# A change to a kernel

A Trainium2 kernel in raw Bass. Each change is traced through the code before it is run; then its result is given, and at the end why.

## The inputs

The reference program's inputs, by name, type and shape:

~~~text
x: float32 [128, 64, 128]
ctx_1024: float32 [128, 64, 128]
mask_BxS2_ik0: int32 [128, 64]
mask_BxSxS2_bf1: bool [128, 64, 64]
L0_xattn_Wq: float32 [128, 128]
L0_xattn_bq: float32 [128]
L0_xattn_Wk: float32 [128, 128]
L0_xattn_bk: float32 [128]
L0_xattn_Wv: float32 [128, 128]
L0_xattn_bv: float32 [128]
L0_xattn_Wo: float32 [128, 128]
L0_xattn_bo: float32 [128]
L0_ffn_Wr: float32 [128, 16]
L0_ffn_br: float32 [16]
L0_ffn_W1: float32 [16, 128, 256]
L0_ffn_b1: float32 [16, 256]
L0_ffn_W2: float32 [16, 256, 128]
L0_ffn_b2: float32 [16, 128]
L1_xattn_Wq: float32 [128, 128]
L1_xattn_Wkv: float32 [128, 256]
L1_xattn_Wo: float32 [128, 128]
L1_ffn_up: float32 [8, 256, 128]
L1_ffn_gate: float32 [8, 256, 128]
L1_ffn_down: float32 [8, 128, 256]
L1_ffn_router: float32 [8, 128]
L1_ffn_w_up_s: float32 [256, 128]
L1_ffn_w_gate_s: float32 [256, 128]
L1_ffn_w_down_s: float32 [128, 256]
~~~

## The kernel

This version passes the check below. Parts that the changes do not touch are left out, as marked.

~~~python
from contextlib import ExitStack
import concourse.bass as bass
from concourse import mybir
F32 = mybir.dt.float32
BF16 = mybir.dt.bfloat16
I32 = mybir.dt.int32
U32 = mybir.dt.uint32
U8 = mybir.dt.uint8
ALU = mybir.AluOpType
ACT = mybir.ActivationFunctionType
AX = mybir.AxisListType
P = 128
B, S, C = 128, 64, 128
TILES = B * S // P
GROUPS = TILES // 2
GT = 2 * P
# ... lines 17 to 19 left out
H0, D0 = 16, 8
PAIRS = H0 // 2
STRIPS = 4
# ... lines 23 to 26 left out
SLOT = 2 * P
LEAD = 2
FINAL_ROW = 2 * C + 16
X_CHUNKS = 4
def needed(count):
    return not isinstance(count, int) or count > 0
def settle(eng, passed):
    eng.sem_inc(passed, 1)
def within(t, n):
    return not isinstance(t, int) or 0 <= t < n
def rounds(eng, body, n, first=1, last=1, start=0):
    for i in range(start, start + first):
        body(i)
    with eng.Fori(start + first, n - last) as i:
        body(i)
    for i in range(n - last, n):
        body(i)
def opening(nc, A, R):
    n = TILES // X_CHUNKS
    with ExitStack() as ctx:
        sem = lambda name: R.semaphore(nc, "op_" + name)
        R.x_loaded = [sem(f"x{c}") for c in range(X_CHUNKS)]
        w_loaded, made, own_ready, st_done = sem("w_loaded"), sem("made"), sem("own_ready"), sem("st_done")
        spread_ready, bias_done, sharp_made = sem("spread_ready"), sem("bias_done"), sem("sharp_made")
        R.later_loaded = sem("later_loaded")
# ... lines 52 to 56 left out
        first = [(R.w0[n][:, :], A["a0_" + n]) for n in ("wk", "wq", "wv", "wo")]
        first += [(R.bv[:, :], A["a0_bv"]), (R.bq[:, :], A["a0_bq"]), (R.bk[:, :], A["a0_bk"]), (R.pad_i[:, :], A["pad"])]
        first += [(R.bo[:, u, :], A["a0_bo"].partition_broadcast(P)) for u in range(2)]
        later = [(R.w1[n][:, :], A["a1_" + n]) for n in ("wq", "wk", "wv", "wo")]
        for tag, (wr, br) in R.router.items():
            later += [(wr[:, :], A[tag + "_wr"]), (br[:, :], A[tag + "_br"].partition_broadcast(P))]
        R.later = len(later)
        @block.sync
        def _(sp):
            for c in range(X_CHUNKS):
                tiles = slice(c * n, (c + 1) * n)
# ... lines 68 to 80 left out
        def _(pool):
# ... lines 82 to 85 left out
            chained(2, pool.affine_select(out=R.ident[:, :], in_=R.ident[:, :], compare_op=ALU.not_equal, fill=1.0,
                                          base=0, pattern=[[-1, P]], channel_multiplier=1))
# ... lines 88 to 93 left out
            for s in range(STRIPS):
                rows = slice(s * P // STRIPS, (s + 1) * P // STRIPS)
                for c in range(2):
                    first_row = c * P // STRIPS
                    chained(9 + 4 * s + 2 * c, pool.affine_select(
                        out=R.causal[rows, c, :], in_=R.causal[rows, c, :], compare_op=ALU.is_ge, fill=BIG,
                        base=first_row, pattern=[[-1, S]], channel_multiplier=1))
                    chained(10 + 4 * s + 2 * c, pool.affine_select(
                        out=R.pick[rows, c, :], in_=R.pick[rows, c, :], compare_op=ALU.not_equal, fill=1.0,
                        base=first_row, pattern=[[-1, S]], channel_multiplier=1))
            chained(25, pool.iota(R.count[:, :], pattern=[[1, R.count.shape[1]]], base=0, channel_multiplier=0))
            chained(26, pool.memset(R.vx0[:, :, :, :, :, :], 0.0))
            for h in range(2):
                rows = slice(h * S, (h + 1) * S)
# ... lines 108 to 133 left out
class Deviations:
    def __init__(self, nc, ctx, R, tag, first, last):
        sem = lambda name: R.semaphore(nc, f"{tag}_{name}")
        self.R, self.tiles = R, slice(first, last)
        self.half = ctx.enter_context(nc.sbuf_tensor(tag + "_half", [P, last - first], F32))
        self.link, self.var_done, self.sd_done, self.ready = sem("link"), sem("var_done"), sem("sd_done"), sem("rstd_ready")
    def first_half(self, dve):
        R, half, link, t = self.R, self.half, self.link, self.tiles
        mean = lambda k: R.stats[:, t, 3 * k + 1]
        m2 = lambda k: R.stats[:, t, 3 * k + 2]
        dve.tensor_tensor(R.mean[:, t], mean(0), mean(1), ALU.add).then_inc(link, 1)
        dve.tensor_tensor(half[:, :], mean(0), mean(1), ALU.subtract).then_inc(link, 1)
        dve.tensor_tensor(R.rstd[:, t], m2(0), m2(1), ALU.add).then_inc(link, 1)
        dve.wait_ge(link, 3)
        dve.tensor_scalar(R.mean[:, t], R.mean[:, t], 0.5, None, ALU.mult).then_inc(link, 1)
        dve.tensor_tensor(half[:, :], half[:, :], half[:, :], ALU.mult).then_inc(link, 1)
        dve.tensor_scalar(R.rstd[:, t], R.rstd[:, t], 1.0 / C, None, ALU.mult).then_inc(link, 1)
        dve.wait_ge(link, 6)
        dve.scalar_tensor_tensor(R.rstd[:, t], half[:, :], 0.25, R.rstd[:, t], ALU.mult, ALU.add).then_inc(self.var_done, 1)
    def second_half(self, dve):
        R, t = self.R, self.tiles
        dve.wait_ge(self.sd_done, 1)
        dve.reciprocal(R.rstd[:, t], R.rstd[:, t]).then_inc(self.ready, 1)
        dve.wait_ge(self.ready, 1)
    def on_scalar(self, act):
        t = self.tiles
        act.wait_ge(self.var_done, 1)
# ... lines 161 to 167 stand in the diff
    RANKS = {i + 2: c for i, c in CHOOSES.items()}
    LAST = NG + LATE + 1
    assert FIRST[-1] == NT
    def place(G):
        return slice(2 * G - max(f for f in FIRST if f <= 2 * G), 2 * G + 2 - max(f for f in FIRST if f <= 2 * G))
    def passes(body, first=0, last=LAST):
        for i in range(first, last + 1):
            body(i // 2, i % 2, i // 2)
    with ExitStack() as ctx:
        sb = lambda name, shape, dt=F32: ctx.enter_context(nc.sbuf_tensor("a0_" + name, shape, dt))
        ps = lambda name, shape: ctx.enter_context(nc.psum_tensor("a0_" + name, shape, F32))
        sem = lambda name: R.semaphore(nc, "a0_" + name)
        x_sb, ident, w = R.x, R.ident, R.w0
        ctxT = sb("ctxT", [P, 2, GT])
        xn, xnT = sb("xn", [P, 2, C]), sb("xnT", [P, GT])
        qx, kx = sb("qx", [P, 2, GT]), sb("kx", [P, 2, PER, GT])
        vx = R.vx0
        mx, rec = sb("mx", [P, 2, H0]), sb("rec", [P, 2, H0])
        pr = sb("pr", [P, 2, H0, S])
        prT = sb("prT", [P, 2, PAIRS, P])
        ao, aoT = sb("ao", [P, 2, H0, D0]), sb("aoT", [P, GT])
        K = Ranks(nc, ctx, A, R, N, max(CHUNKS))
        DEV = Deviations(nc, ctx, R, "n0b", TILES // X_CHUNKS, TILES)
# ... lines 191 to 197 stand in the diff
        ps_o = ps("ps_o", [P, 512])
# ... lines 199 to 205 stand in the diff
        st0_done, slots_done, table_ready = sem("st0_done"), sem("slots_done"), sem("table_ready")
        xn_ready, xb_done, xk_done, xnT_ready, kx_ready = (sem(n) for n in ("xn_ready", "xb_done", "xk_done", "xnT_ready", "kx_ready"))
        qv_done, qv_ready = sem("qv_done"), sem("qv_ready")
        s_done, mx_done, d_ready, p_ready = sem("s_done"), sem("mx_done"), sem("d_ready"), sem("p_ready")
        t_done, t_evac, o_done = sem("t_done"), sem("t_evac"), sem("o_done")
# ... lines 211 to 217 stand in the diff
            def load(G, g):
                if needed(G - 1):
                    sp.wait_ge(qv_done, G - 1)
                sp.dma_start(ctxT[:, g, :], A["ctxT"][:, bass.ds(GT * G, GT)]).then_inc(loaded[g], 16)
            def body(i):
                for g in range(2):
                    load(2 * i + g, g)
            rounds(sp, body, NG // 2, last=0)
            K.load_weights(sp, shared=False)
            sp.wait_ge(R.later_loaded, 16 * R.later)
# ... lines 228 to 230 left out
        def _(pool):
            def bias(G):
                pool.wait_ge(xn_ready, 2 * G + 2)
                settle(pool, passed)
                pool.tensor_tensor(x_sb[:, bass.ds(2 * G, 2), :], x_sb[:, bass.ds(2 * G, 2), :], R.bo[:, :, :], ALU.add).then_inc(xb_done, 1)
            def inverse(D):
                pool.wait_ge(ag_done, D + 1)
                settle(pool, passed)
                pool.tensor_scalar(var[:, :], mv[:, :, 1], EPS, None, ALU.add).then_inc(var_ready, 1)
# ... lines 240 to 251 stand in the diff
            for h in range(2):
                pool.memset(R.vx1[h * S:(h + 1) * S, :, :, P + h], 1.0).then_inc(ones_made, 1)
            pool.wait_ge(ones_made, 4)
            pool.affine_select(out=R.earlier[:, :], in_=R.ones[:, :], compare_op=ALU.is_gt, fill=0.0,
                               base=0, pattern=[[1, P]], channel_multiplier=-1).then_inc(earlier_made, 1)
            pool.wait_ge(earlier_made, 1)
            pool.memset(R.kx1[:, :, :, :], 0.0).then_inc(earlier_made, 1)
            pool.wait_ge(earlier_made, 2)
# ... lines 260 to 263 left out
            def body(p, k, low):
                i = 2 * p + k
                if within(i + 2, NG):
# ... lines 267 to 283 stand in the diff
        @block.vector
        def _(dve):
            def norm(G):
                if needed(G):
                    dve.wait_ge(xk_done, G)
                for u in range(2):
                    dve.tensor_scalar(xn[:, u, :], x_sb[:, 2 * G + u, :], R.mean[:, bass.ds(2 * G + u, 1)], R.rstd[:, bass.ds(2 * G + u, 1)],
                                      ALU.subtract, ALU.mult).then_inc(xn_ready, 1)
            def statistics(g, k):
                dve.wait_ge(x_done, g + 1)
                settle(dve, passed)
                for u in range(2):
                    dve.bn_stats(st[:, 2 * k + u, :], x_sb[:, 2 * g + u, :]).then_inc(st_done, 1)
            def aggregate(D):
                dve.wait_ge(st_done, 4 * D + 4)
                settle(dve, passed)
                for m in range(4):
                    last = dve.bn_aggr(mv[:, m, :], st[:, m, :])
# ... lines 302 to 314 stand in the diff
                return t.rearrange("p (s j) -> p s j", s=STRIPS)
            def peak(i, u):
                dve.tensor_reduce(by_strip(mx[:, u, :]), scores(u), AX.X, ALU.max).then_inc(mx_done, 1)
            def below(i, u):
# ... lines 319 to 322 left out
                dve.tensor_tensor(pr[:, u, :, :].rearrange("p (s j) k -> p s j k", s=STRIPS), scores(u), peaks,
                                  ALU.subtract).then_inc(d_ready, 1)
            def shares(g):
                dve.wait_ge(o_done, g + 1)
                dve.reciprocal(rec[:, :, :], o_cols[:, :, :, D0]).then_inc(rec_done, 1)
                dve.wait_ge(rec_done, g + 1)
                dve.tensor_tensor(ao[:, :, :, :], o_cols[:, :, :, 0:D0],
                                  rec[:, :, :].rearrange("p u (h a) -> p u h a", a=1).broadcast_to([P, 2, H0, D0]),
                                  ALU.mult).then_inc(ao_ready, 1)
            def keep_logits(r):
                dve.wait_ge(l_done, r + 1)
                dve.tensor_tensor(K.logits[:, place(r), :], l_ps.rearrange("p (u e) -> p u e", u=2),
                                  br[:, :].rearrange("p (a e) -> p a e", a=1).broadcast_to([P, 2, E]), ALU.add).then_inc(l_ready, 1)
            def add_output(g):
                dve.wait_ge(y_done, g + 1)
                dve.wait_ge(xb_done, g + 1)
                dve.tensor_tensor(x_sb[:, bass.ds(2 * g, 2), :], y_ps, x_sb[:, bass.ds(2 * g, 2), :], ALU.add).then_inc(x_done, 1)
# ... lines 340 to 342 left out
            for t in range(n, TILES):
                if t % n == 0:
                    dve.wait_ge(R.x_loaded[t // n], 16)
                dve.bn_stats(R.stats[:, t, :], x_sb[:, t, :]).then_inc(st0_done, 1)
            dve.wait_ge(st0_done, TILES - n)
            DEV.first_half(dve)
            K.begin(dve)
            DEV.second_half(dve)
            def body(p, k, low):
# ... lines 352 to 360 stand in the diff
                    statistics(i - 2, k)
                if scored:
                    dve.wait_ge(s_done, i + 1)
                    peak(i, 0)
                if k == 1 and routed:
                    aggregate(p - 1)
                if scored:
# ... lines 368 to 388 stand in the diff
            dve.sem_inc(slots_done, 1)
            dve.wait_ge(table_ready, 1)
            K.keep_slots(dve, ps_s[0:1, 0, 0:2 * P])
        @block.scalar
        def _(act):
            def spread(G, g, heads):
                for j in heads:
                    last = act.activation(kx[:, g, j, :], ps_p[:, GT:2 * GT], ACT.Identity,
# ... lines 397 to 399 left out
            def turned(G):
                act.wait_ge(xk_done, G + 1)
                act.activation(xnT[:, :], ps_p[:, 0:GT], ACT.Copy).then_inc(xnT_ready, 1)
            def qv(G, g):
                act.wait_ge(qv_done, G + 1)
                for e in range(2):
                    rows = slice(e * S, (e + 1) * S)
                    act.activation(vx[rows, g, :, :, e, 0:D0], v_ps[rows], ACT.Copy)
                act.activation(qx[:, g, :], ps_p[:, 0:GT], ACT.Identity, bias=R.bq[:, 0:1]).then_inc(qv_ready, 1)
# ... lines 409 to 412 left out
            def evacuate(i, u):
                for half in range(2):
                    js = slice(4 * half, 4 * half + 4)
                    act.wait_ge(t_done, 4 * i + 2 * u + half + 1)
                    act.activation(prT[:, u, js, :], ps_t[:, js, :], ACT.Copy).then_inc(t_evac, 1)
# ... lines 418 to 421 left out
            def body(p, k, low):
                i = 2 * p + k
                routed = 2 * low + k >= LATE and within(i - LATE, NG)
                if within(i - 1, NG):
                    weigh(i - 1, 1)
                if within(i + 1, NG):
                    turned(i + 1)
                    spread(i + 1, 1 - k, range(0, 1))
                if within(i - 1, NG):
                    evacuate(i - 1, 1)
                if within(i + 1, NG):
# ... lines 433 to 446 stand in the diff
        @block.tensor
        def _(pe):
            def proj_xk(G, g, use):
# ... lines 450 to 455 left out
                pe.matmul(ps_p[:, GT:2 * GT], w["wk"][:, :], ctxT[:, g, :], start=True, stop=True).then_inc(xk_done, 1)
            def proj_qv(G, g):
# ... lines 458 to 463 left out
                pe.matmul(ps_p[:, 0:GT], w["wq"][:, :], xnT[:, :], start=True, stop=True).then_inc(qv_done, 1)
            def scores(i, g):
# ... lines 466 to 468 left out
                at = [(slice(32 * s, 32 * s + 32), slice(b * S, (b + 1) * S), s) for s in range(STRIPS) for b in range(2)]
# ... lines 470 to 493 left out
            def weighted(i, u, g):
                if u == 0 and needed(i):
                    pe.wait_ge(x_done, i)
                if u == 0 and needed(i + 1 - LATE):
                    pe.wait_ge(l_ready, i + 1 - LATE)
                for half in range(2):
                    pe.wait_ge(t_evac, 4 * i + 2 * u + half + 1)
                    for b in range(2):
                        for j in range(4 * half, 4 * half + 4):
                            rows = slice(b * S, (b + 1) * S)
                            last = pe.matmul(ps_o[rows, 144 * u + 18 * j:144 * u + 18 * j + 18], prT[:, u, j, rows],
# ... lines 505 to 509 left out
            proj_xk(1, 1, 0)
            def body(p, k, low):
                i = 2 * p + k
                r = i - LATE
                routed = 2 * low + k >= LATE and within(r, NG)
                ranks = isinstance(i, int) and i in RANKS
                if within(i, NG):
                    scores(i, k)
                if within(i - 1, NG):
                    turn(i - 1, 1)
                    weighted(i - 1, 0, 1 - k)
                    weighted(i - 1, 1, 1 - k)
                if within(i + 1, NG):
                    proj_qv(i + 1, 1 - k)
                if ranks:
                    if RANKS[i] == 0:
                        pe.wait_ge(earlier_made, 1)
# ... lines 527 to 540 stand in the diff
                if within(i, NG):
                    turn(i, 0)
                if routed:
                    pe.wait_ge(rT_ready, r + 1)
                    if r == 0:
                        pe.wait_ge(R.later_loaded, 16 * R.later)
                    if needed(r):
                        pe.wait_ge(l_ready, r)
                    if within(i - 1, NG):
                        pe.wait_ge(ao_ready, i)
                    else:
                        pe.wait_ge(x_done, NG)
                    for v in range(2):
                        last = pe.matmul(l_ps[:, v * E:(v + 1) * E], xnT2[:, v * P:(v + 1) * P], wr[:, :], start=True, stop=True)
                    last.then_inc(l_done, 1)
                if within(i - 1, NG):
                    pe.wait_ge(aoT_ready, i)
                    for u in range(2):
                        last = pe.matmul(y_ps[:, u, :], aoT[:, u * P:(u + 1) * P], w["wo"][:, :], start=True, stop=True)
                    last.then_inc(y_done, 1)
                if within(i + 2, NG):
                    proj_xk(i + 2, k, p + 1)
            passes(body)
# ... lines 564 to 567 left out
def layer1_attention(nc, A, R, N):
    NG, NB, K = GROUPS, 4, N.top
    AHEAD = 3
    with ExitStack() as ctx:
        sb = lambda name, shape, dt=F32: ctx.enter_context(nc.sbuf_tensor("a1_" + name, shape, dt))
        ps = lambda name, shape: ctx.enter_context(nc.psum_tensor("a1_" + name, shape, F32))
        sem = lambda name: R.semaphore(nc, "a1_" + name)
# ... lines 575 to 577 left out
        comb, mv = sb("comb", [P, 2, 2, 6]), sb("mv", [P, 2, 2, 2])
        log_var, rstd = sb("log_var", [P, 2, 2]), sb("rstd", [P, 2, 2])
# ... lines 580 to 589 left out
        ps_xk, ps_qv, ps_s, ps_t, ps_o, ps_a, ps_y = (ps(n, [P, 512]) for n in ("xk", "qv", "s", "t", "o", "a", "y"))
# ... lines 591 to 596 left out
        hide_ready, passed = sem("hide_ready"), sem("passed")
# ... lines 598 to 604 left out
        def _(sp):
            def body(i):
                for g in range(NB):
                    G = NB * i + g
                    if needed(G - NB + 1):
                        sp.wait_ge(hide_ready, G - NB + 1)
                    if needed(G - NB + 1):
                        sp.wait_ge(qv_done, G - NB + 1)
                    sp.dma_start(ctxT[:, g, :], A["ctxT"][:, bass.ds(GT * G, GT)]).then_inc(loaded[g], 16)
                    sp.dma_start(mask[:, g, :, :], A["mask"].rearrange("(t p) k -> p t k", p=P)[:, bass.ds(2 * G, 2), :]).then_inc(loaded[g], 16)
# ... lines 615 to 626 left out
        def _(dve):
# ... lines 628 to 671 left out
            def body(i):
# ... lines 673 to 740 left out
            def qv(G, g):
                act.wait_ge(qv_done, G + 1)
                act.activation(qT[:, g % 2, :], ps_qv[:, 0:GT], ACT.Copy)
                for h in range(H1):
                    rows = slice(h * S, (h + 1) * S)
                    last = act.activation(vx[rows, g, :, h * D1:(h + 1) * D1],
                                          ps_qv[rows, GT:2 * GT].rearrange("p (b d) -> p b d", b=4), ACT.Copy)
                last.then_inc(qv_ready, 1)
# ... lines 749 to 761 left out
            def body(i):
                for g in range(NB):
                    G, m = NB * i + g, g % 2
                    if within(G, NG):
                        masks(G, g, i)
                    if within(G + 2, NG):
                        deviation(G + 2, m)
                    if within(G - 2, NG):
                        if needed(G - 1):
                            act.wait_ge(aoT_done, G - 1)
                        act.activation(aoT[:, :], ps_a[:, 0:GT], ACT.Copy).then_inc(aoT_ready, 1)
                    if within(G - 1, NG):
                        if needed(G):
                            act.wait_ge(t_done, G)
                        act.activation(prT[:, :, :], ps_t[:, 0:GT].rearrange("p (u q) -> p u q", u=2), ACT.Copy).then_inc(prT_ready, 1)
                    if within(G + 1, NG):
                        qv(G + 1, (g + 1) % NB)
                    if within(G, NG):
                        act.wait_ge(d_ready, G + 1)
                        act.activation(pr[:, m, :, :, :], pr[:, m, :, :, :], ACT.Exp, scale=D1 ** -0.5).then_inc(p_ready, 1)
                    if within(G + 2, NG):
                        xk(G + 2, m)
# ... lines 784 to 786 left out
        def _(pe):
# ... lines 788 to 810 left out
            def body(i):
                for g in range(NB):
# ... lines 813 to 847 left out
                    if within(G - 1, NG):
# ... lines 849 to 852 left out
                        for u in range(2):
                            for b in range(2):
                                rows = slice(b * S, (b + 1) * S)
# ... lines 856 to 861 left out
def end_phase(nc, R):
    numbers = sorted(s.num for s in R.semaphores)
    first = 0
    for n in range(1, len(numbers) + 1):
        if n == len(numbers) or numbers[n] != numbers[n - 1] + 1:
            R.stale.append(range(numbers[first], numbers[n - 1] + 1))
            first = n
    for s in R.semaphores:
        nc.release_semaphore(s)
    R.semaphores = []
# ... lines 872 to 875 left out
    R.stale = []
class Routing:
    REGION = B * S + SLOT
    def __init__(self, nc, ctx, tag, experts, top, width, final=False):
        sb = lambda name, shape, dt=F32: ctx.enter_context(nc.sbuf_tensor(f"{tag}_{name}", shape, dt))
        self.tag, self.experts, self.top, self.width = tag, experts, top, width
        self.slots = TILES * P * top // SLOT + experts
        self.final, self.row = final, FINAL_ROW if final else C
        self.spare = experts * self.REGION if final else 0
        rows = experts * self.REGION + (SLOT if final else 0)
# ... lines 886 to 895 left out
        self.pos_i = sb("pos_i", [P, top, TILES], I32)
        self.shift = sb("shift", [P, experts])
        self.slot_e = sb("slot_e", [P, LEAD + self.slots], I32)
        self.slot_row = sb("slot_row", [P, self.slots], I32)
class Ranks:
    def __init__(self, nc, ctx, A, R, N, most):
        sb = lambda name, shape, dt=F32: ctx.enter_context(nc.sbuf_tensor(f"{N.tag}r_{name}", shape, dt))
# ... lines 903 to 909 stand in the diff
        self.chosen = sb("chosen", [P, most, E], BF16)
        self.e_f = sb("e_f", [P, E])
        self.start, self.base = sb("start", [P, E]), sb("base", [P, E])
        self.rank, self.prod = sb("rank", [P, most, E]), sb("prod", [P, most, E])
        self.cnt_i, self.tail = sb("cnt_i", [P, E], I32), sb("tail", [P, E], I32)
        self.need, self.ends, self.ends2 = (sb(n, [P, E]) for n in ("need", "ends", "ends2"))
# ... lines 916 to 920 left out
        self.ew_loaded, self.ws_loaded, self.link, self.kept = sem("ew_loaded"), sem("ws_loaded"), sem("link"), sem("kept")
        self.chosen_ready, self.ranked, self.read, self.routed = (sem(n) for n in ("chosen_ready", "ranked", "read", "routed"))
        self.sent, self.tail_ready, self.cleared = sem("sent"), sem("tail_ready"), sem("cleared")
    def load_weights(self, sp, shared):
        A, N, tag = self.A, self.N, self.N.tag
        WE = A[tag + "_w"].shape[2]
        loads = 0
        if shared:
            sp.dma_start(N.ws[:, 0:2 * FF], A[tag + "_ws"]).then_inc(self.ws_loaded, 16)
# ... lines 930 to 937 left out
    def clear_tails(self, sp, blank):
        N = self.N
# ... lines 940 to 944 left out
        for first in range(0, N.experts, 4):
            rows = self.nc.values_load_multi_w_load_instructions(
                self.tail[0:1, first:first + 4], engines=[mybir.EngineType.SP], min_val=0, max_val=N.last_row)[1]
            for row in rows:
                sp.dma_start(N.rows_in[bass.ds(row, SLOT), :].rearrange("(p u) c -> p u c", p=P), blank).then_inc(self.cleared, 16)
        sp.wait_ge(self.cleared, 16 * clears)
        sp.wait_ge(self.ew_loaded, 16 * self.loads)
    def send(self, pool, c, first, last):
        N = self.N
        pool.wait_ge(self.routed, c + 1)
        pool.wait_ge(self.kept, (last + 1) // 2)
        for t in range(first, last):
            for k in range(N.top):
                pool.indirect_dma_start(N.rows_in, bass.IndirectOffsetOnAxis(ap=N.pos_i[:, k, t:t + 1], axis=0),
# ... lines 959 to 964 stand in the diff
            last = pe.matmul(rank_ps[:, t + 1:n + 1, :], self.R.ones[:, :], chosen[:, t:t + 1, :].broadcast_to([P, n - t, E]),
                             start=False, stop=(t == n - 1), skip_group_check=True)
        last.then_inc(self.ranked, 1)
    def step(self, dve, *instructions):
        for x in instructions:
            x.then_inc(self.link, 1)
        self.links += len(instructions)
        dve.wait_ge(self.link, self.links)
    def over_tiles(self, t, n):
        return t.rearrange("p (a e) -> p a e", a=1).broadcast_to([P, n, self.N.experts])
    def begin(self, dve):
        step, R, N, E = self.step, self.R, self.N, self.N.experts
# ... lines 977 to 980 left out
    def best_of(self, dve, first, places):
        tiles = list(enumerate(range(places.start, places.stop)))
        self.step(dve, *[dve.max(self.N.best[:, first + u, :], self.logits[:, t, :]) for u, t in tiles])
        self.step(dve, *[dve.max_index(self.index[:, t, :], self.N.best[:, first + u, :], self.logits[:, t, :]) for u, t in tiles])
    def choose(self, dve, first, n):
        step, N, tiles = self.step, self.N, slice(first, first + n)
        step(dve, dve.tensor_copy(self.index_f[:, 0:n, :], self.index[:, 0:n, 0:N.top]))
        step(dve, *[dve.tensor_tensor(N.hit[:, k, tiles, :], self.over_tiles(self.e_f[:, :], n),
                                      self.index_f[:, 0:n, k:k + 1].broadcast_to([P, n, N.experts]), ALU.is_equal) for k in range(N.top)])
        if N.top == 2:
            dve.tensor_tensor(self.chosen[:, 0:n, :], N.hit[:, 0, tiles, :], N.hit[:, 1, tiles, :], ALU.add).then_inc(self.chosen_ready, 1)
        else:
            dve.tensor_copy(self.chosen[:, 0:n, :], N.hit[:, 0, tiles, :]).then_inc(self.chosen_ready, 1)
    def positions(self, dve, rank_ps, c, first, n):
        step, N, tiles = self.step, self.N, slice(first, first + n)
        dve.wait_ge(self.ranked, c + 1)
        step(dve, dve.tensor_tensor(self.rank[:, 0:n, :], rank_ps[:, 0:n, :], self.over_tiles(self.base[:, :], n), ALU.add))
        step(dve, dve.tensor_tensor(self.base[:, :], rank_ps[:, n, :], self.base[:, :], ALU.add))
        dve.sem_inc(self.read, 1)
        for k in range(N.top):
            step(dve, dve.tensor_tensor(self.prod[:, 0:n, :], N.hit[:, k, tiles, :], self.rank[:, 0:n, :], ALU.mult))
            step(dve, dve.tensor_reduce(N.pos[:, k, tiles], self.prod[:, 0:n, :], AX.X, ALU.add))
            step(dve, dve.tensor_copy(N.pos_i[:, k, tiles], N.pos[:, k, tiles]))
        dve.sem_inc(self.routed, 1)
    def starts(self, dve):
        E = self.N.experts
        step = lambda *instructions: self.step(dve, *instructions)
        base, start, need, shift, cnt_i = self.base, self.start, self.need, self.shift, self.cnt_i
        dve.tensor_copy(self.tail[:, :], base[:, :]).then_inc(self.tail_ready, 1)
        step(dve.tensor_tensor(need[:, :], base[:, :], start[:, :], ALU.subtract))
        step(dve.tensor_scalar(cnt_i[:, :], need[:, :], float(SLOT - 1), None, ALU.add))
        step(dve.tensor_scalar(cnt_i[:, :], cnt_i[:, :], SLOT.bit_length() - 1, None, ALU.arith_shift_right))
        step(dve.tensor_copy(need[:, :], cnt_i[:, :]))
        step(dve.tensor_copy(self.ends[:, :], need[:, :]))
# ... lines 1015 to 1021 left out
    def slot_experts(self, dve):
        N, E = self.N, self.N.experts
        step = lambda *instructions: self.step(dve, *instructions)
# ... lines 1025 to 1031 left out
    def slot_rows(self, dve):
        N, E = self.N, self.N.experts
        step = lambda *instructions: self.step(dve, *instructions)
# ... lines 1035 to 1042 left out
    def slots_by_partition(self, dve):
        N, E, pair = self.N, self.N.experts, self.by_partition
        step = lambda *instructions: self.step(dve, *instructions)
# ... lines 1046 to 1054 left out
        N = self.N
        dve.tensor_copy(N.slot_e[0:1, LEAD:], turned[:, 0:N.slots])
        dve.tensor_copy(N.slot_row[0:1, :], turned[:, P:P + N.slots])
def route_and_share(nc, A, R, N):
    E = N.experts
    STEPS, FOUR, CHUNK, RING = TILES // 4, 4 * P, 16, 9
# ... lines 1061 to 1063 left out
    with ExitStack() as ctx:
        sb = lambda name, shape, dt=F32: ctx.enter_context(nc.sbuf_tensor(f"f1r_{name}", shape, dt))
        ps = lambda name, shape: ctx.enter_context(nc.psum_tensor(f"f1r_{name}", shape, F32))
        sem = lambda name: R.semaphore(nc, f"f1r_{name}")
        wr, br = R.router["f1"]
        K = Ranks(nc, ctx, A, R, N, CHUNK)
        D = Deviations(nc, ctx, R, "n3", 0, TILES)
        rows = K.xn_all
# ... lines 1072 to 1077 left out
        rank_ps = ps_r[:, 0:(CHUNK + 1) * E].rearrange("p (t e) -> p t e", e=E)
        made, blank_ready, ids_ready, away_ready = sem("made"), sem("blank_ready"), sem("ids_ready"), sem("away_ready")
        xn_ready, xT_done, xT_ready = sem("xn_ready"), sem("xT_done"), sem("xT_ready")
        l_done, l_ready = sem("l_done"), sem("l_ready")
# ... lines 1082 to 1125 left out
        def _(dve):
# ... lines 1127 to 1132 left out
            for G in range(GROUPS + 1):
                m = G % 2
                if G < STEPS:
                    dve.wait_ge(l_done, G + 1)
                    at = 4 * G % CHUNK
# ... lines 1138 to 1163 left out
        def _(pe):
# ... lines 1165 to 1178 left out
            def gate_and_up(G):
                m, at = G % 2, G % 2 * GT
# ... lines 1181 to 1210 left out
def experts(nc, A, R, N, gated, out=None):
    tag, NS = N.tag, N.slots
# ... lines 1213 to 1217 left out
    with ExitStack() as ctx:
        sb = lambda name, shape, dt=F32: ctx.enter_context(nc.sbuf_tensor(f"{tag}e_{name}", shape, dt))
        ps = lambda name, shape: ctx.enter_context(nc.psum_tensor(f"{tag}e_{name}", shape, F32))
        sem = lambda name: R.semaphore(nc, f"{tag}e_{name}")
        NB = 8 if N.final else 4
        x = sb("x", [P, NB, T, N.row])
        xT = sb("xT", [P, 2, SLOT])
        w = sb("w", [P, NB, W])
        hg = sb("hg", [P, HALVES, SLOT])
        hT = sb("hT", [P, 2, HALVES, SLOT])
# ... lines 1228 to 1233 stand in the diff
        STORES = T if N.final else 1
        ps_x, ps_y = [ps(f"ps_x{i}", [P, 512]) for i in range(2)], [ps(f"ps_y{i}", [P, 512]) for i in range(2)]
        ps_h = [ps(f"ps_h{i}", [P, H // P, SLOT]) for i in range(2)]
# ... lines 1237 to 1240 left out
        block = ctx.enter_context(nc.Block(no_gpsimd_drain=True))
# ... lines 1242 to 1244 left out
        def _(sp):
            def body(i):
                rows = table(N.slot_row[0:1, bass.ds(NB * i, NB)], NB, mybir.EngineType.SP, N.last_row)
                for n in range(NB):
                    J = NB * i + n
                    if needed(J - NB + 1):
                        sp.wait_ge(y_ready if N.final else xT_done, J - NB + 1)
                    sp.dma_start(x[:, n, :, :], N.rows_in[bass.ds(rows[n], SLOT), :].rearrange("(p u) c -> p u c", p=P)).then_inc(loaded[n], 16)
            rounds(sp, body, NS // NB, last=0)
# ... lines 1254 to 1260 stand in the diff
                    if N.final:
                        for u in range(T):
                            pool.indirect_dma_start(rows_of_out, bass.IndirectOffsetOnAxis(ap=ids[:, n, u:u + 1], axis=0), y[:, n, u, :], None,
# ... lines 1264 to 1274 stand in the diff
        def _(dve):
            def weights(J, n, e):
                if needed(J - NB + 1):
# ... lines 1278 to 1280 left out
                dve.tensor_copy(w[:, n, :], N.w[:, bass.ds(e, 1), :].rearrange("p a c -> p (a c)")).then_inc(w_ready, 1)
            def body(i):
# ... lines 1283 to 1285 left out
                for n in range(NB):
                    J, m = NB * i + n, n % 2
                    if gated and within(J, NS):
# ... lines 1289 to 1291 left out
                        dve.tensor_tensor(hT[:, m, :, :], ps_h[m][:, 0:HALVES, :], hg[:, :, :], ALU.mult).then_inc(h_ready, 1)
# ... lines 1293 to 1307 left out
            first = table(N.slot_e[0:1, LEAD:2 * LEAD], LEAD, mybir.EngineType.DVE, N.experts - 1)
# ... lines 1309 to 1321 left out
        def _(act):
# ... lines 1323 to 1328 left out
            def body(i):
                for n in range(NB):
                    J, m = NB * i + n, n % 2
                    if within(J + 1, NS):
                        turned(J + 1, 1 - m)
                    act.wait_ge(h_done, J + 1)
                    if gated:
                        if needed(J):
                            act.wait_ge(h_ready, J)
                        act.activation(hg[:, :, :], ps_h[m][:, HALVES:2 * HALVES, :], ACT.Silu).then_inc(g_ready, 1)
                    else:
                        if needed(J - 1):
                            act.wait_ge(y_done, J - 1)
                        for j in range(HALVES):
                            last = act.activation(hT[:, m, j, :], ps_h[m][:, j, :], ACT.Gelu, bias=w[:, n, B1 + j:B1 + j + 1])
                        last.then_inc(h_ready, 1)
            rounds(act, body, NS // NB)
        @block.tensor
        def _(pe):
# ... lines 1348 to 1356 left out
            def body(i):
                for n in range(NB):
                    J, m = NB * i + n, n % 2
                    if within(J + 1, NS):
                        turn(J + 1, (n + 1) % NB, i + (n + 1) // NB)
                    if within(J, NS):
                        pe.wait_ge(xT_ready, J + 1)
                        pe.wait_ge(w_ready, J + 1)
                        if needed(J - 1):
                            pe.wait_ge(h_ready, J - 1)
                        for j in range(H // P):
                            last = pe.matmul(ps_h[m][:, j, :], w[:, n, j * P:(j + 1) * P], xT[:, m, :], start=True, stop=True)
                        last.then_inc(h_done, 1)
                    if within(J - 1, NS):
                        l = (n - 1) % NB
                        if needed(J):
                            pe.wait_ge(h_ready, J)
                        if needed(J - 2):
                            pe.wait_ge(y_ready, J - 2)
                        for u in range(T):
                            for j in range(HALVES):
                                last = pe.matmul(ps_y[1 - m][:, u * P:(u + 1) * P], hT[:, 1 - m, j, u * P:(u + 1) * P],
                                                 w[:, l, H + j * C:H + (j + 1) * C], start=(j == 0), stop=(j == HALVES - 1))
                        last.then_inc(y_done, 1)
# ... lines 1381 to 1384 left out
        sb = lambda name, shape, dt=F32: ctx.enter_context(nc.sbuf_tensor(name, shape, dt))
        self.semaphores, self.stale = [], []
        self.x = sb("x_sb", [P, TILES, C])
        self.stats = sb("stats", [P, TILES, 6])
        self.mean, self.rstd = sb("mean", [P, TILES]), sb("rstd", [P, TILES])
        self.ident = sb("ident", [P, P])
# ... lines 1391 to 1394 left out
        self.earlier, self.ones = sb("earlier", [P, P], BF16), sb("ones", [P, P], BF16)
# ... lines 1396 to 1440 left out
def program(nc, A, out):
    with ExitStack() as ctx:
        R = Resident(nc, ctx, A)
# ... lines 1444 to 1452 stand in the diff
        with ExitStack() as layer:
            N = Routing(nc, layer, "f1", E1, 1, 2 * FF + HALVES * C, final=True)
            route_and_share(nc, A, R, N)
            experts(nc, A, R, N, gated=True, out=out)
        end_phase(nc, R)
# ... lines 1458 to 1461 left out
def kernel(**inputs):
# ... lines 1463 to 1466 left out
    A = {n[3:]: nc.dram_tensor(n, a.shape, mybir.dt.from_np(a.dtype), kind="ExternalInput").ap() for n, a in arrays.items()}
# ... lines 1468 to 1471 left out
~~~

## The check

Each version is built for the chip and then run in the instruction-level simulator with its race detector on. The run must end, and the outputs must be finite and agree with the reference within bounds. A version can fail by a data race, a semaphore race, a deadlock, NaN or inf, wrong values, a read of memory that it has not written, or a refusal by the build. The simulator fills memory that was never written with NaN and refuses most reads of bytes that still belong to an earlier tile.

## Change 1, to the kernel above

~~~diff
--- before.py
+++ after.py
@@ -161,7 +161,7 @@
         act.activation(self.R.rstd[:, t], self.R.rstd[:, t], ACT.Sqrt, bias=self.R.eps[:, 0:1]).then_inc(self.sd_done, 1)
 def layer0_attention(nc, A, R, N):
     NT, NG, E = TILES, GROUPS, N.experts
-    CHUNKS = [8] * 7 + [4, 4]
+    CHUNKS = [8] * 6 + [4] * 4
     FIRST = [sum(CHUNKS[:c]) for c in range(len(CHUNKS) + 1)]
     LATE = 3
     CHOOSES = {FIRST[c + 1] // 2 - 1 + LATE: c for c in range(len(CHUNKS))}
@@ -191,7 +191,7 @@
         (wr, br) = R.router["f0"]
         st, mv = sb("st", [P, 4, 6]), sb("mv", [P, 4, 2])
         var, rstd = sb("var", [P, 4]), sb("rstd", [P, 4])
-        xn2, xnT2 = sb("xn2", [P, 2, C]), sb("xnT2", [P, GT])
+        xnT2 = sb("xnT2", [P, GT])
         ps_s = ps("ps_s", [P, STRIPS, 512])
         ps_t = ps("ps_t", [P, PAIRS, P])
         ps_p = ps("ps_p", [P, 512])
@@ -199,7 +199,8 @@
         o_cols = ps_o[:, 0:2 * H0 * (D0 + 1)].rearrange("p (u h c) -> p u h c", u=2, c=D0 + 1)
         l_ps = ps_o[:, 2 * H0 * (D0 + 1):2 * H0 * (D0 + 1) + 2 * E]
         y_ps = ps_o[:, 0:GT].rearrange("p (u c) -> p u c", u=2)
-        rank_ps = ps_t[:, PAIRS // 2:, :].rearrange("p j q -> p (j q)")[:, 0:(max(CHUNKS) + 1) * E].rearrange("p (t e) -> p t e", e=E)
+        first_rank = 2 * H0 * (D0 + 1) + 2 * E
+        rank_ps = ps_o[:, first_rank:first_rank + (max(CHUNKS) + 1) * E].rearrange("p (t e) -> p t e", e=E)
         v_ps = ps_p[:, GT:2 * GT].rearrange("p (b j d) -> p b j d", b=4, d=D0)
         loaded = [sem(f"loaded{g}") for g in range(2)]
         passed, ones_made, earlier_made, zeros_made = sem("passed"), sem("ones_made"), sem("earlier_made"), sem("zeros_made")
@@ -211,7 +212,7 @@
         rec_done, ao_ready, aoT_done, aoT_ready = sem("rec_done"), sem("ao_ready"), sem("aoT_done"), sem("aoT_ready")
         y_done, x_done = sem("y_done"), sem("x_done")
         st_done, ag_done, var_ready, rstd_ready = sem("st_done"), sem("ag_done"), sem("var_ready"), sem("rstd_ready")
-        xn2_ready, x2_done, rT_done, rT_ready, l_done, l_ready = (sem(n) for n in ("xn2_ready", "x2_done", "rT_done", "rT_ready", "l_done", "l_ready"))
+        rT_done, rT_ready, l_done, l_ready = (sem(n) for n in ("rT_done", "rT_ready", "l_done", "l_ready"))
         block = ctx.enter_context(nc.Block(no_gpsimd_drain=True))
         @block.sync
         def _(sp):
@@ -240,12 +241,6 @@
                 pool.wait_ge(var_ready, D + 1)
                 settle(pool, passed)
                 pool.tensor_tensor(rstd[:, :], var[:, :], R.minus_half[:, :], ALU.pow).then_inc(rstd_ready, 1)
-            def second(r):
-                t = bass.ds(2 * r, 2)
-                pool.wait_ge(xn2_ready, 2 * r + 2)
-                settle(pool, passed)
-                pool.tensor_tensor(x_sb[:, t, :], x_sb[:, t, :], xn2[:, :, :], ALU.add).then_inc(x2_done, 1)
-                pool.tensor_copy(K.xn_all[:, t, :], xn2[:, :, :]).then_inc(K.kept, 1)
             pool.memset(R.vx1[:, :, :, :], 0.0).then_inc(ones_made, 1)
             pool.memset(R.ones[:, :], 1.0).then_inc(ones_made, 1)
             pool.wait_ge(ones_made, 2)
@@ -267,17 +262,15 @@
                     bias(i + 2)
                 if k == 1 and low >= 1 and within(i - LATE, NG):
                     inverse(p - 1)
-                if 2 * low + k >= LATE and within(i - LATE, NG):
-                    second(i - LATE)
             MOST, sent = 3, 0
             for i in range(LAST + 2):
-                if i <= LAST:
-                    body(i // 2, i % 2, i // 2)
                 ranked = [FIRST[c + 1] for at, c in RANKS.items() if at < i]
                 tiles = min(MOST, max(ranked, default=0) - sent)
                 for t in range(sent, sent + tiles):
                     K.send(pool, max(c for c in range(len(CHUNKS)) if FIRST[c] <= t), t, t + 1)
                 sent += tiles
+                if i <= LAST:
+                    body(i // 2, i % 2, i // 2)
             for t in range(sent, TILES):
                 K.send(pool, max(c for c in range(len(CHUNKS)) if FIRST[c] <= t), t, t + 1)
             pool.wait_ge(K.sent, 16 * TILES * N.top)
@@ -302,13 +295,11 @@
                 last.then_inc(ag_done, 1)
             def second_norm(r, D, k):
                 dve.wait_ge(rstd_ready, D + 1)
-                if needed(r):
-                    dve.wait_ge(rT_done, r)
-                    dve.wait_ge(K.kept, r)
                 for u in range(2):
                     m = 2 * (1 - k) + u
-                    dve.tensor_scalar(xn2[:, u, :], x_sb[:, 2 * r + u, :], mv[:, m, 0:1], rstd[:, m:m + 1],
-                                      ALU.subtract, ALU.mult).then_inc(xn2_ready, 1)
+                    last = dve.tensor_scalar(K.xn_all[:, 2 * r + u, :], x_sb[:, 2 * r + u, :], mv[:, m, 0:1], rstd[:, m:m + 1],
+                                             ALU.subtract, ALU.mult)
+                last.then_inc(K.kept, 1)
             def scores(u):
                 return ps_s[:, :, u * PER * S:(u + 1) * PER * S].rearrange("p s (j k) -> p s j k", j=PER)
             def by_strip(t):
@@ -352,9 +343,6 @@
                 i = 2 * p + k
                 scored, added = within(i, NG), within(i - 1, NG)
                 routed = 2 * low + k >= LATE and within(i - LATE, NG)
-                if LATE < i <= NG + LATE:
-                    dve.wait_ge(l_ready, i - LATE)
-                    K.best_of(dve, 2 * (i - LATE - 1), place(i - LATE - 1))
                 if within(i + 2, NG):
                     norm(i + 2)
                 if within(i - 2, NG):
@@ -368,21 +356,24 @@
                     below(i, 0)
                 if routed:
                     second_norm(i - LATE, p - 2 + k, k)
-                if isinstance(i, int) and i in RANKS:
-                    c = RANKS[i]
-                    K.positions(dve, rank_ps, c, FIRST[c], CHUNKS[c])
                 if added:
                     shares(i - 1)
                 if scored:
                     peak(i, 1)
                     below(i, 1)
+                if LATE < i <= NG + LATE:
+                    dve.wait_ge(l_ready, i - LATE)
+                    K.best_of(dve, 2 * (i - LATE - 1), place(i - LATE - 1))
+                if i - 1 in CHOOSES:
+                    c = CHOOSES[i - 1]
+                    K.choose(dve, FIRST[c], CHUNKS[c])
+                if i in RANKS:
+                    c = RANKS[i]
+                    K.positions(dve, rank_ps, c, FIRST[c], CHUNKS[c])
                 if added:
                     add_output(i - 1)
                 if routed:
                     keep_logits(i - LATE)
-                if i - 1 in CHOOSES:
-                    c = CHOOSES[i - 1]
-                    K.choose(dve, FIRST[c], CHUNKS[c])
             passes(body)
             K.starts(dve)
             K.slots_by_partition(dve)
@@ -433,14 +424,14 @@
                     spread(i + 1, 1 - k, range(1, PER))
                 if within(i, NG):
                     weigh(i, 0)
-                if within(i + 1, NG):
-                    qv(i + 1, 1 - k)
                 if routed:
                     act.wait_ge(rT_done, i - LATE + 1)
                     act.activation(xnT2[:, :], ps_t[:, 0:2, :].rearrange("p v q -> p (v q)"), ACT.Copy).then_inc(rT_ready, 1)
                 if within(i - 1, NG):
                     act.wait_ge(aoT_done, i)
                     act.activation(aoT[:, :], ps_t[:, 4:6, :].rearrange("p v q -> p (v q)"), ACT.Copy).then_inc(aoT_ready, 1)
+                if within(i + 1, NG):
+                    qv(i + 1, 1 - k)
                 if within(i, NG):
                     evacuate(i, 0)
             passes(body)
@@ -527,14 +518,12 @@
                         pe.wait_ge(R.later_loaded, 16 * R.later)
                     K.rank_matmuls(pe, rank_ps, RANKS[i], CHUNKS[RANKS[i]])
                 if routed:
-                    pe.wait_ge(xn2_ready, 2 * r + 2)
+                    pe.wait_ge(K.kept, r + 1)
                     for v in range(2):
-                        last = pe.transpose(ps_t[:, v, :], xn2[:, v, :], ident[:, :])
+                        last = pe.transpose(ps_t[:, v, :], K.xn_all[:, 2 * r + v, :], ident[:, :])
                     last.then_inc(rT_done, 1)
                 if within(i - 1, NG):
                     pe.wait_ge(ao_ready, i)
-                    if ranks:
-                        pe.wait_ge(K.read, RANKS[i] + 1)
                     for u in range(2):
                         last = pe.transpose(ps_t[:, 4 + u, :], ao[:, u, :, :].rearrange("p h d -> p (h d)"), ident[:, :])
                     last.then_inc(aoT_done, 1)
@@ -903,7 +892,7 @@
         sem = lambda name: R.semaphore(nc, f"{N.tag}r_{name}")
         E, K = N.experts, N.top
         self.nc, self.A, self.R, self.N, self.links = nc, A, R, N, 0
-        self.xn_all = sb("xn_all", [P, TILES, N.row])
+        self.xn_all = sb("xn_all", [P, TILES, N.row]) if N.final else N.xn_all
         self.logits = sb("logits", [P, most, E])
         self.index = sb("index", [P, most, 8], U32)
         self.index_f = sb("index_f", [P, most, K])
@@ -959,6 +948,8 @@
                                         self.xn_all[:, t, :], None).then_inc(self.sent, 16)
     def rank_matmuls(self, pe, rank_ps, c, n):
         pe.wait_ge(self.chosen_ready, c + 1)
+        if needed(c):
+            pe.wait_ge(self.read, c)
         E, chosen = self.N.experts, self.chosen
         pe.matmul(rank_ps[:, 0:n, :], self.R.earlier[:, :], chosen[:, 0:n, :], start=True, stop=False, skip_group_check=True)
         for t in range(n):
@@ -1228,6 +1219,7 @@
         y = sb("y", [P, NB, T, C])
         if not N.final:
             prod, moved, place_link = sb("prod", [P, TILES, N.experts]), sb("moved", [P, TILES]), sem("place_link")
+            x2_done = sem("x2_done")
         if N.final:
             ids = sb("ids", [P, NB, T], I32)
             rows_of_out = out.rearrange("p t c -> (p t) c")
@@ -1254,7 +1246,7 @@
         @block.gpsimd
         def _(pool):
             clear_stale(pool, R)
-            def body(i):
+            def body(i, summed):
                 for n in range(NB):
                     J = NB * i + n
                     pool.wait_ge(y_ready, J + 1)
@@ -1264,11 +1256,19 @@
                                                     bounds_check=B * S - 1, oob_is_err=False).then_inc(stored[n], 16)
                     else:
                         pool.dma_start(N.rows_out[bass.ds(SLOT * J, SLOT), :].rearrange("(p u) c -> p u c", p=P), y[:, n, :, :]).then_inc(stored[n], 16)
+                        if summed and n % 2 == 1:
+                            t = bass.ds(NB * i + n - 1, 2)
+                            pool.tensor_tensor(R.x[:, t, :], R.x[:, t, :], N.xn_all[:, t, :], ALU.add).then_inc(x2_done, 1)
             if N.final:
                 for i in range(NS // NB):
-                    body(i)
+                    body(i, False)
             else:
-                rounds(pool, body, NS // NB)
+                SUMS = TILES // NB
+                body(0, True)
+                with pool.Fori(1, SUMS) as i:
+                    body(i, True)
+                with pool.Fori(SUMS, NS // NB) as i:
+                    body(i, False)
             for n in range(NB):
                 pool.wait_ge(stored[n], 16 * STORES * (NS // NB))
         @block.vector
@@ -1444,9 +1444,11 @@
         opening(nc, A, R)
         with ExitStack() as layer:
             N = Routing(nc, layer, "f0", E0, 2, FF + HALVES * C + HALVES + C)
-            layer0_attention(nc, A, R, N)
-            end_phase(nc, R)
-            experts(nc, A, R, N, gated=False)
+            with ExitStack() as rows:
+                N.xn_all = rows.enter_context(nc.sbuf_tensor("f0_xn_all", [P, TILES, C], F32))
+                layer0_attention(nc, A, R, N)
+                end_phase(nc, R)
+                experts(nc, A, R, N, gated=False)
             end_phase(nc, R)
             layer1_attention(nc, A, R, N)
         end_phase(nc, R)
~~~

### Trace

1. The hunks, in order.
 - `CHUNKS` becomes six 8s and four 4s.
 - `xn2` goes.
 - `rank_ps` moves from the second bank of `ps_t` to `ps_o`, after `l_ps`.
 - `xn2_ready` and `x2_done` leave layer 0.
 - Pool's `second` goes, and its sends come before `body(i)`.
 - `second_norm` writes `K.xn_all` and increments `K.kept` once per group.
 - In the DVE body, `best_of`, `choose` and `positions` move after `shares` and the second `below`.
 - On ACT, `qv` moves after the two `ps_t` copies.
 - PE waits on `K.kept`, transposes from `xn_all`, and loses the `K.read` wait before the `ao` transposes.
 - `xn_all` becomes `N.xn_all` for f0, and `rank_matmuls` waits `read >= c`.
 - `experts` adds `xn_all` into `R.x` on Pool.
 - `program` gives `f0_xn_all` an outer scope.

2. Chunks. The sum is 6*8 + 4*4 = 64, so the assert on `NT` holds. `FIRST` is 0,8,16,24,32,40,48,52,56,60,64. `CHOOSES` keys are 6,10,14,18,22,26,28,30,32,34 and `RANKS` keys are 8,12,16,20,24,28,30,32,34,36. `LAST` is 32+3+1 = 36, so the last rank falls inside `passes`. `choose` runs on DVE at i = 7,11,...,35, one trip before each rank. Its `best_of` for the last pair (i = 7 handles r = 3, tiles 6 and 7) stands just above it, and `keep_logits(4)`, which reuses place 0, stands below. Logits and index reuse close by DVE order with the `link` waits.

3. `xn_all` and `kept`. Is `kept >= (last+1)//2` still right in `send`? Tile 7 has last = 8, so it waits for 4, the increments of groups 0..3. Each increment hangs on the second `tensor_scalar`; DVE is strict FIFO. PE waits `K.kept, r + 1` before transposing group r. Every row has its own place in `xn_all`, so the removed waits against overwriting `xn2` have no buffer left to protect. The bytes belong to `rows`, which spans layer 0 and `experts`. For "f1" `N.final` is true and the old allocation is used. Closed.

4. Residual sum. Are all 64 tiles added once? NB = 4 and SUMS = 16. i = 0 covers pairs 0 and 2, i = 15 covers 60 and 62. The loops are 0, 1..15, then 16 to NS//NB. `second_norm` reads `x_sb` before the sum, in the phase before. Both operands are SBUF, legal on Pool. The code that ends the phase is partly left out and is not judged.

5. Pool order. Does a send placed before `body(i)` block something DVE needs? The send at i takes ranks with `at < i`, whose `positions` run in DVE trip i-1 at the latest. That trip uses `xb_done` from bias calls of Pool trips already issued, and `rstd_ready` likewise. No cycle.

6. ACT order. `qv(i+1)` now follows waits on `rT_done` and `aoT_done`. PE issues `proj_qv(i+1)` before both transposes. The `ao` transposes wait `ao_ready, i`, which comes from `shares(i-1)` and needs only `o_done`. No cycle shows in the printed lines.

7. `rank_ps` placement and size. `first_rank` is 288 + 2E and the span is 9E, so it needs 11E <= 224; with E = 16 the end is 320 + 144 = 464 columns. E0 stands in left-out lines; at E = 16 it fits. The whole of `ps_o` is one bank of 512 fp32: `o_cols` 0..287, `y_ps` 0..255, `l_ps` from 288, and now `rank_ps`. The rank group starts with `start=True` and its matmuls are consecutive on PE, so no other group opens between them and the cleared bits harm nobody's sum.

8. Who else touches that bank while rank is written? Take i = 8, c = 0. PE trip 8 runs `weighted(7, 0)` and `weighted(7, 1)` (the second set completes `o_done` = 8), `proj_qv(9, ...)`, then `rank_matmuls`. Its waits are `earlier_made`, `later_loaded` and `chosen_ready >= 1`; `read` is not needed at c = 0. `chosen_ready` = 1 comes from DVE trip 7. DVE trip 8 runs `shares(7)`: `dve.wait_ge(o_done, 8)`, then `reciprocal(rec, o_cols[..., D0])` and the `tensor_tensor` from `o_cols`, both reading `ps_o` in all quadrants. Is either ordered with the rank matmuls?

9. Testing it: the order must come from PE waiting for `ao_ready` 8. That wait stands only after the `ranks` block, before the `ao` transposes and the logits. The waits of `proj_qv(9)` are left out, but what could they learn? ACT before its `qv` does `turned(9)`, `spread(9)`, `evacuate(7,1)` and `weigh(8,0)`. The last needs `below(8,0)`, which DVE issues before `shares(7)`. None of these follows `shares(7)`. For c = 1, at i = 12, `read >= 1` dates from DVE trip 8 and `chosen_ready >= 2` from trip 11, again before `shares(11)`. So PE writes columns of `ps_o` while DVE may be reading `o_cols` there.

10. The columns differ; does that save it? The Trainium skill's PSUM page says a TensorE write and a VectorE read on one bank and quadrant collide even at disjoint columns, and that guarding must go by bank. The code guards this way: `weighted` waits `l_ready, i + 1 - LATE` although columns 0..287 miss `l_ps`, and the logits wait `x_done, NG` although `y_ps` misses `l_ps`.

11. The other side, the read of rank. DVE trip 8 reads `rank_ps` in `positions` after `shares(7)`, `peak(8,1)` and `below(8,1)`, then `best_of`. PE after `ranked` = 1 goes on: `kept >= 6`, transposes, `ao_ready >= 8` (set in `shares`, before `positions`), `rT_ready >= 6`, `l_ready >= 5`, then the logits matmuls into `l_ps`, then `y_ps`. None waits for `K.read` = 1; that wait was removed, and the new one in `rank_matmuls` only protects the next chunk. So logits and output matmuls write `ps_o` unordered with the DVE reads of `rank_ps`. A second conflict in the same trip.

12. Would values suffer another way first? Only the rank matmuls write the columns of `rank_ps`, and those of the next chunk wait for `K.read`, so rank bytes are not overwritten. The trouble is the shared bank only. Nothing found deadlocks and nothing unwritten is read.

13. Ranking. The unordered pair of step 9 is met at trip 8, before that of step 11, and recurs at ranks up to i = 32 where `shares` still runs. Both are missing order within a PSUM bank, so a data race report is the expected first failure. The residual doubt is whether the detector counts disjoint columns, and timing that might keep the pairs apart.

Verdict before the run: it fails with a data race (chance of passing: 14 in 100).

### Result

The version failed with a data race.

~~~text
PsumBankConflict: PSUM bank conflict (core 0): PE WRITE(a0_ps_o) and the earlier DVE READ(a0_ps_o) both use PSUM bank 7, partitions 0-31, and nothing orders them: the earlier instruction is DVE instruction #232 and engine PE is only synchronized with DVE instructions through #223.
Prior Instruction I-1592 : DVE Reciprocal wait:S[a0_o_done]>=8 out=[dt.float32@a0_rec_set:[[32, 128], [1, 32]]] in=[dt.float32@a0_ps_o_set+8:[[512, 128], [9, 32]]]  update:S[a0_rec_done]++1
Current Instruction I-4766 :  PE Matmult wait:S[f0r_chosen_ready]>=1 out=[dt.float32@a0_ps_o_set+320:[[512, 128], [1, 128]]] in=[dt.bfloat16@f0r_chosen_set:[[128, 128], [1, 128]], dt.bfloat16@earlier_set:[[128, 128], [1, 128]]] start_tensor_calc=True stop_tensor_calc=False tile_size=(128, 128) tile_position=(0, 0) 
~~~

## Trying a fix

Step 9 found it: DVE #232, `reciprocal` in `shares(7)`, reads bank 7; PE's chunk-0 rank matmul, synchronized through #223, lacks `ao_ready >= 8`. Repair also supplies step 11's `K.read` order, trip 34's `l_ready` order, and a wait for the unawaited `x2_done`.

~~~diff
--- before.py
+++ after.py
@@ -517,4 +517,8 @@
                         pe.wait_ge(earlier_made, 1)
                         pe.wait_ge(R.later_loaded, 16 * R.later)
+                    if within(i - 1, NG):
+                        pe.wait_ge(ao_ready, i)
+                    else:
+                        pe.wait_ge(l_ready, min(r, NG))
                     K.rank_matmuls(pe, rank_ps, RANKS[i], CHUNKS[RANKS[i]])
                 if routed:
@@ -530,4 +534,6 @@
                 if within(i, NG):
                     turn(i, 0)
+                if ranks:
+                    pe.wait_ge(K.read, RANKS[i] + 1)
                 if routed:
                     pe.wait_ge(rT_ready, r + 1)
@@ -1272,4 +1278,6 @@
             for n in range(NB):
                 pool.wait_ge(stored[n], 16 * STORES * (NS // NB))
+            if not N.final:
+                pool.wait_ge(x2_done, TILES // 2)
         @block.vector
         def _(dve):
~~~

Rank matmuls now follow the reads of `o_cols`, or of `l_ps` in the tail, and the next write to that bank follows the reads of `rank_ps` in `positions`. Those DVE reads need only PE work issued before each wait, so no cycle shows. The 32 sums match the `x2_done` count. Left-out waits around `ps_t` and the reordered `qv`, or a fault in the later phases, remain the main risk. Chance of passing: 77 in 100.

The patched version passed the check.

The run confirms that the patched version passes the check; it was not run on a chip. By the printed lines both orders, `shares` before the ranks and the `rank_ps` reads of `positions` before the logits, are cured. The `l_ready` wait at trip 36, the `K.read` wait there and the change's own `read` wait in layer 0 add no needed order. Up to trip 32 the new `ao_ready` wait also holds the transposes from `xn_all` behind `shares`; beside the reads of `rank_ps` in `positions` PE may still run those transposes, the `ao` ones and `turn(i, 0)`, but not the logits. No run tested the `x2_done` wait, or any hunk, alone.

## Why change 1 failed

The rule is that engines sharing PSUM are ordered by bank and quadrant, not by column. It is the message's rule and that of the Trainium skill's PSUM page. Before the change `rank_ps` lay in `ps_t`, away from what `shares` reads, and the `K.read` wait guarded the `ao` transposes in its bank.

A chip would be harmed when the accesses overlap: that page measured errors and wrong reads even at disjoint columns. Not run here.

The trace in hindsight. The forecast was right. Steps 8 and 9 decided it, and both the pair they name and the conclusion hold.

One sentence of step 9 is wrong: its list of what ACT does before its `qv` omits `weigh(7, 1)` and the two `ps_t` copies that change 1 puts before `qv`. The second copy waits `aoT_done` 8, which PE reaches only after `ao_ready` 8, so it does follow `shares(7)`. The conclusion stands, because PE issues `proj_qv(9)` and the rank matmuls before those transposes and cannot have waited for that copy.

Step 6 is too short where it says that `ao_ready` needs only `o_done`: in DVE order `shares(i-1)` also stands behind the waits of its trip before it, such as `s_done` and the `rstd_ready` of `second_norm`.

The message's offset 320 and width 128 give E = 16 and settle step 7's doubt; the report itself settles the doubt about disjoint columns in step 13. Step 9 left the unseen waits of `proj_qv(9)` open, and the message shows that they do not order the pair.

The fault of step 11 is real by the code, but no message named it; the patched version orders it with `K.read` before the logits. Late ranks have a further gap that the trace did not list: at trip 34 no `weighted` call supplies the `l_ready` wait, and the patched version adds it. Step 4 left the end of the phase unjudged; nothing waited on `x2_done` in the printed lines, and no run showed a fault there.

To carry over. When a PSUM view moves into a bank with other users, list every read and write of that bank in the same quadrants by the other engines, in the same trip and in the trips before it that may still be running, whatever the columns. Find for each the wait that orders it with the new matmuls, and for the new view's read the wait that holds back the bank's next matmul.
